# A change to a kernel

A Trainium2 kernel in raw Bass. Each change is traced through the code before it is run; then its result is given, and at the end why.

## The inputs

From the reference program:

~~~python
kernel_name = 'mk_early_fusion_d1_tok_img768_r4_c4f79b'
~~~

The reference program's inputs, by name, type and shape:

~~~text
x: float32 [4, 3, 96, 96]
txt: float32 [4, 512, 192]
L0_tok_curve: int32 [256, 2]
L0_tok_proj_w: float32 [192, 3]
L0_tok_proj_b: float32 [192]
L0_attn_Wq: float32 [192, 768]
L0_attn_Wk: float32 [192, 768]
L0_attn_Wv: float32 [192, 384]
L0_attn_Wg: float32 [192, 384]
L0_attn_Wo: float32 [384, 192]
L0_attn_gn_weight: float32 [384]
L0_attn_gn_bias: float32 [384]
L0_ffn_P: float32 [8, 192, 16]
L0_ffn_C: float32 [8, 64, 16]
L0_ffn_W1: float32 [8, 64, 16, 32]
L0_ffn_b1: float32 [8, 64, 32]
L0_ffn_W2: float32 [8, 64, 32, 16]
L0_ffn_b2: float32 [8, 64, 16]
L0_ffn_G1: float32 [128, 64]
L0_ffn_g1b: float32 [64]
L0_ffn_G2: float32 [64, 192]
L0_ffn_g2b: float32 [192]
~~~

## The kernel

This version passes the check below. Parts that the changes do not touch are left out, as marked.

~~~python
from contextlib import ExitStack
import concourse.bass as bass
from concourse import mybir
F32 = mybir.dt.float32
BF16 = mybir.dt.bfloat16
I32 = mybir.dt.int32
ALU = mybir.AluOpType
ACT = mybir.ActivationFunctionType
AXX = mybir.AxisListType.X
P = 128
B, CIN, IMG = 4, 3, 96
NPATCH, TXT, D = 256, 512, 192
D2 = D - P
T = NPATCH + TXT
CH = T // P
TILES = B * CH
PAIRS = TILES // 2
H, DQK, DV = 6, 128, 64
QK = H * DQK
HV = H * DV
VP = HV // P
S, R, M, TOPK, HID, GH = 8, 16, 64, 4, 32, 64
BLK = 512
NBLK = B * T // BLK
# ... lines 25 to 34 stand in the diff
def ds(start, size):
    return bass.ds(start, size)
def fused_layer(nc, t):
    out = t["out"]
# ... lines 39 to 45 stand in the diff
        def sb(name, shape, dt=F32):
            return alloc(ctx, name, shape, dt)
# ... lines 48 to 50 left out
        ident = sb("ident", [P, P])
        act_carrier = sb("act_carrier", [P, 1])
# ... lines 53 to 57 left out
        lns = sb("lns", [P, 4, TILES + 2])
        with ExitStack() as region:
# ... lines 60 to 68 stand in the diff
            taken = alloc(region, "taken", [P, S, M])
            wn = alloc(region, "wn", [P, S, M])
        gap = ctx.enter_context(nc.sbuf_tensor("region_one", [P, 2 * TILES * VP * P], F32))
        with ExitStack() as region:
# ... lines 73 to 99 left out
            pixT = alloc(region, "pixT", [B * CIN + 1, 2, P])
            wblk = alloc(region, "wblk", [B * CIN + 1, B * D])
# ... lines 102 to 108 stand in the diff
        g1 = sb("g1", [P, 2, GH])
        g1b = sb("g1b", [GH, 1])
        g2 = sb("g2", [GH + 1, D])
        uT = sb("uT", [GH + 1, BLK])
        wo = sb("wo", [P, VP, D])
        gnw = sb("gnw", [P, VP])
        gnb = sb("gnb", [P, VP])
        gmv = sb("gmv", [P, B, VP, 2])
# ... lines 117 to 136 stand in the diff
        def bank(n, a=0, b=512, p0=0, p1=P):
            return ps[p0:p1, n * 512 + a:n * 512 + b]
        block = ctx.enter_context(nc.Block())
        names = ("ld_img ld_text ld_attn ld_late ld_w1 ld_scr st_w1 st_z hot seen picked_s pix_t pixt_s img image "
                 "st1 ln_var ln_std xn_d xn_t xn_e "
                 "q0 q1 k0 k1 v0 v1 g0 g1s rq0 rq1 rk0 rk1 ve0 ve1 ge0 ge1 aq0 aq1 ak0 ak1 tq0 tq1 tk0 tk1 "
# ... lines 143 to 159 stand in the diff
            sp.dma_start(curve_n[:, :, :], t["curve"].rearrange("(n p) c -> p n c", p=P)).then_inc(s["ld_img"], 16)
            sp.dma_start(iota_p[:, :], t["iota_p"]).then_inc(s["ld_img"], 16)
# ... lines 162 to 165 left out
            sp.dma_start(ident[:, :], t["ident"]).then_inc(s["ld_img"], 16)
            for b in range(B):
                first = 12 * (b // 2) + 4 + b % 2
# ... lines 169 to 184 left out
            for dst, src in ((gnw[:, :], t["gnw"]), (gnb[:, :], t["gnb"]),
# ... lines 186 to 189 left out
                sp.dma_start(dst, src).then_inc(s["ld_late"], 16)
            sp.wait_ge(s["st_w1"], 96)
            for n, k in enumerate((0, 1, 0, 2, 0, 1)):
                sp.dma_start(w1st[R * n:R * n + R, :, :],
                             w1_parts[k].rearrange("(s r) n -> r s n", r=R)).then_inc(s["ld_scr"], 16)
            for k in range(3):
                sp.dma_start(w1st[96 + k:97 + k, :, :],
# ... lines 197 to 256 stand in the diff
            pe.wait_ge(s["ld_img"], 16 * 7)
            pe.wait_ge(s["hot"], 1)
            for n in range(2):
                for k in range(3):
                    mm = pe.matmul(bank(3 * n + k, 0, 384), row_hot[:, n * P:n * P + P],
# ... lines 262 to 264 left out
            for n in range(2):
                mm = pe.transpose(bank(6, n * P, n * P + P, 0, B * CIN + 1), pix[:, n, :], ident[:, :])
# ... lines 267 to 373 left out
            with pe.Fori(0, NBLK) as k:
                for x in range(4):
                    pe.wait_ge(s["yg_d"], k * 4 + x + 1)
                    pe.wait_ge(s["res"], LENT + k * 4)
                    for g in range(VP):
                        mm = pe.matmul(bank(2 + x, 0, D), yg[:, x, g, :], wo[:, g, :], start=(g == 0), stop=(g == VP - 1))
                    mm.then_inc(s["wo_s"], 1)
            def turn_x2(i):
                pe.wait_ge(s["x2_d"], i + 1)
                pe.wait_ge(s["x2_e"], LENT + i)
                for n in range(4):
                    pe.transpose(bank(4, n * P, n * P + P), x2[:, n, 0:P], ident[:, :])
                    mm = pe.transpose(bank(5, n * P, n * P + P, 0, D2), x2[:, n, P:D], ident[:, :])
                mm.then_inc(s["x2_t"], 1)
            def project_z(i):
                pe.wait_ge(s["x2_e"], LENT + i + 1)
# ... lines 390 to 492 stand in the diff
            act.copy(w1p[:, 0, :], w1f)
            act.copy(b1p[:, 0, :], b1f).then_inc(s["b_hi"], 1)
            act.wait_ge(s["pix_t"], 1)
            act.copy(pixT[:, :, :], bank(6, 0, 2 * P, 0, B * CIN + 1).rearrange("p (n t) -> p n t", n=2)).then_inc(s["pixt_s"], 1)
            act.wait_ge(s["img"], 1)
            for n in range(2):
                for k in range(2):
                    mm = act.copy(h[:, 12 * k + 2 * n:12 * k + 2 * n + 2, :],
# ... lines 501 to 551 left out
            def x2_out(i):
# ... lines 553 to 555 left out
                act.copy(x2T[0:D2, 1, :], bank(5, 0, 512, 0, D2)).then_inc(s["x2_e"], 1)
            def z_out(i):
                act.wait_ge(s["z_s"], LENT + i + 1)
                act.wait_ge(s["st_z"], LENT + 16 * i)
                act.copy(zT[:, ds(i * BLK, BLK)], bank(6))
                act.copy(zp[:, 0, :], bank(6)).then_inc(s["z_hi"], 1)
# ... lines 562 to 616 stand in the diff
            def link(ins):
                links[0] += 1
# ... lines 619 to 657 left out
            dve.tensor_tensor(b1p[:, 2, :], b1f, b1p[:, 1, :], ALU.subtract).then_inc(s["w1_lo"], 1)
# ... lines 659 to 754 left out
            with dve.Fori(0, NBLK) as k:
# ... lines 756 to 763 left out
                    dve.tensor_tensor(hx, bank(2 + x, 0, D), hx, ALU.add).then_inc(s["res"], 1)
                dve.wait_ge(s["res"], LENT + k * 4 + 4)
# ... lines 766 to 768 left out
                ins.then_inc(s["st1"], 1)
            dve.wait_ge(s["st1"], TILES + PAIRS + NBLK)
# ... lines 771 to 778 stand in the diff
                dve.wait_ge(s["x2_t"], LENT + i)
                for n in range(4):
# ... lines 781 to 784 left out
            def z_rest(i):
                dve.wait_ge(s["z_hi"], i + 1)
                dve.wait_ge(s["z_lo"], LENT + i)
                dve.tensor_tensor(zr[:, :], bank(6), zp[:, 0, :], ALU.subtract).then_inc(s["z_r"], 1)
            def z_low(i):
# ... lines 790 to 802 stand in the diff
                if g0 == 0:
                    dve.wait_ge(s["s_copied"], tile + 1)
                    dve.wait_ge(s["p_dist"], LENT + tile)
                    dve.wait_ge(s["p_taken"], LENT + tile)
                    carry_waits()
                for g in range(g0, g1):
                    ins = dve.max(top8[:, g, :], sc[:, g, 0:M])
                if g1 < S:
                    return
                ins.then_inc(s["t_top"], 1)
                dve.wait_ge(s["t_top"], tile * 3 + 1)
                dve.tensor_copy(top4[:, :, :], top8[:, :, 0:TOPK]).then_inc(s["t_top"], 1)
                dve.wait_ge(s["t_top"], tile * 3 + 2)
                dve.memset(top8[:, :, TOPK:8], FILLER).then_inc(s["t_top"], 1)
            def mark(tile, g0, g1):
                if g0 == 0:
                    dve.wait_ge(s["t_top"], tile * 3 + 3)
                    carry_waits()
                for g in range(g0, g1):
                    ins = dve.match_replace(mr[:, g, :], top8[:, g, :], sc[:, g, :], TAKEN)
                if g1 == S:
                    ins.then_inc(s["t_mr"], 1)
            def normaliser(tile):
                dve.wait_ge(s["e_done"], tile + 1)
                dve.wait_ge(s["p_w"], LENT + tile)
                dve.tensor_reduce(norm[:, 0, :], dist[:, S * M:].rearrange("p (s k) -> p s k", k=TOPK), AXX,
                                  ALU.add).then_inc(s["n_done"], 1)
                dve.wait_ge(s["n_done"], LENT + tile * 3 + 1)
                dve.tensor_scalar(norm[:, 0, :], norm[:, 0, :], -TAKEN, None, ALU.mult).then_inc(s["n_done"], 1)
                dve.wait_ge(s["n_done"], LENT + tile * 3 + 2)
                dve.reciprocal(norm[:, 1, :], norm[:, 0, :]).then_inc(s["n_done"], 1)
            x2_make(0)
            dve.memset(zst[96:99, :, :, :], 1.0).then_inc(s["ready"], 1)
# ... lines 836 to 891 stand in the diff
                pool.nop().then_inc(s[n], LENT)
            with pool.Fori(0, PAIRS) as k:
                for x in range(2):
                    for kind, what in enumerate("qk"):
                        n = 2 * x + kind
                        pool.wait_ge(s[f"r{what}{x}"], k + 1)
                        pool.tensor_tensor(t1[:, n, :, :].rearrange("p h d -> p (h d)"),
# ... lines 899 to 905 stand in the diff
                pool.wait_ge(s["s_copied"], tile + 1)
                pool.tensor_tensor(dist[:, 0:S * M].rearrange("p (s m) -> p s m", m=M), sc[:, :, 0:M],
# ... lines 908 to 933 stand in the diff
    return v.rearrange("p (o q d) -> p o q d", o=1, q=1).to_broadcast([v.shape[0], n, m, v.shape[1]])
def _last(v, n):
# ... lines 936 to 944 stand in the diff
    half = DQK // 2
    inv = 1.0 / 10000.0 ** (np.arange(half) / half)
# ... lines 947 to 955 left out
    row = (1 - gamma[:, None] ** (pos[None, :] + 1)) / (1 - gamma[:, None])
# ... lines 957 to 959 left out
    sel = np.zeros((3, 32, 8, 4, HID))
# ... lines 961 to 964 left out
    return {"rope": rope.astype(f), "oscale": osc.astype(f), "vscale": vsc.astype(f),
            "causal": np.triu(np.ones((P, P))).astype(f), "ident": np.eye(P, dtype=f),
            "sel": sel.reshape(96, 2, BLK).astype(f), "halves": halves.astype(f),
            "iota_p": np.arange(P, dtype=f)[:, None], "iota_x": np.tile(np.arange(IMG, dtype=f), (P, 1))}
def layouts(i):
# ... lines 970 to 973 left out
    for b in range(B):
        wblk[CIN * b:CIN * b + CIN, D * b:D * b + D] = g["L0_tok_proj_w"].T
        wblk[B * CIN, D * b:D * b + D] = g["L0_tok_proj_b"]
# ... lines 977 to 987 stand in the diff
        "x": g["x"], "txt": g["txt"], "curve": g["L0_tok_curve"], "wblk": wblk,
        "wcat": np.concatenate([g["L0_attn_Wq"], g["L0_attn_Wk"], g["L0_attn_Wv"], g["L0_attn_Wg"]], 1),
# ... lines 990 to 997 stand in the diff
    import concourse.bacc as bacc
# ... lines 999 to 1010 left out
~~~

## The check

Each version is built for the chip and then run in the instruction-level simulator with its race detector on. The run must end, and the outputs must be finite and agree with the reference within bounds. A version can fail by a data race, a semaphore race, a deadlock, NaN or inf, wrong values, a read of memory that it has not written, or a refusal by the build. The simulator fills memory that was never written with NaN and refuses most reads of bytes that still belong to an earlier tile.

## Change 1, to the kernel above

~~~diff
--- before.py
+++ after.py
@@ -25,10 +25,9 @@
 NIT = NBLK * 4
 LEAD = 5
 LENT = 1
-UNITS = 32
 RING = 16
-AHEAD = 6
-ABANK, WBANK, TURNS = 0, 3, 3
+GROUPS = NIT * 8
+JBANK, TBANK, WBANK, YBANK = 2, 4, 5, 7
 TAKEN = -2.0 ** 100
 FILLER = -2.0 ** 101
 EPS = 1e-5
@@ -39,7 +38,8 @@
     w1_parts = nc.dram_tensor("w1_parts", (3, P, M * HID), BF16, kind="Internal").ap()
     b1_parts = nc.dram_tensor("b1_parts", (3, P, P), BF16, kind="Internal").ap()
     z_parts = nc.dram_tensor("z_parts", (3, P, B * T), BF16, kind="Internal").ap()
-    w_parts = nc.dram_tensor("w_parts", (3, S * M, B * T), BF16, kind="Internal").ap()
+    w_parts = nc.dram_tensor("w_parts", (3, S * M // 2, B * T), BF16, kind="Internal").ap()
+    w_rows = nc.dram_tensor("w_rows", (2, M, NBLK, 2, BLK), F32, kind="Internal").ap()
     with ExitStack() as ctx:
         def alloc(stack, name, shape, dt=F32):
             return stack.enter_context(nc.sbuf_tensor(name, shape, dt))
@@ -60,9 +60,11 @@
             oT = alloc(region, "oT", [P, TILES, VP, P])
             gate = alloc(region, "gate", [P, TILES, VP, P])
         with ExitStack() as region:
-            ysum = alloc(region, "ysum", [P, 13, BLK])
+            ysum = alloc(region, "ysum", [P, 2 * NBLK, BLK])
             zst = alloc(region, "zst", [P, 2, 4, BLK], BF16)
-            wst = alloc(region, "wst", [P, 2, 4, BLK], BF16)
+            wst = alloc(region, "wst", [P, 2, 2, BLK], BF16)
+            wbc = alloc(region, "wbc", [P, 4, 2, BLK])
+            wT_odd = alloc(region, "wT_odd", [P, 4, BLK])
             sc = alloc(region, "sc", [P, S, M + 4])
             mr = alloc(region, "mr", [P, S, M + 4])
             dist = alloc(region, "dist", [P, S * M + S * TOPK])
@@ -102,7 +104,7 @@
         w1st = sb("w1st", [P, S, M * HID], BF16)
         zT = sb("zT", [P, B * T])
         w2cur = sb("w2cur", [P, 8, 4, 32])
-        b2w = sb("b2w", [P, 4, P])
+        b2w = sb("b2w", [P, S, 32])
         sel = sb("sel", [96, 8, P], BF16)
         cblk = sb("cblk", [P, S * M])
         pw = sb("pw", [P, 2, P])
@@ -117,20 +119,19 @@
         gtmp = sb("gtmp", [P, 6, B, VP])
         gscale = sb("gscale", [P, B, VP])
         gbias = sb("gbias", [P, B, VP])
-        yg = sb("yg", [P, 4, VP, P])
-        zcur = sb("zcur", [P, P])
         carrier = sb("carrier", [P, 1])
         top8 = sb("top8", [P, S, 8])
         top4 = sb("top4", [P, S, TOPK])
         norm = sb("norm", [P, 2, S])
-        wp = sb("wp", [P, 3, 4, P], BF16)
-        wr = sb("wr", [P, 4, P])
-        wT = sb("wT", [P, 4, P])
+        wp = sb("wp", [P, 3, 2, P], BF16)
+        wr = sb("wr", [P, 2, P])
+        wT_even = sb("wT_even", [P, 4, BLK])
         with ExitStack() as region:
             zp = alloc(region, "zp", [P, 3, BLK], BF16)
             zr = alloc(region, "zr", [P, BLK])
             x2 = alloc(region, "x2", [P, 4, D])
             x2T = alloc(region, "x2T", [P, 2, BLK])
+            yg = alloc(region, "yg", [P, 4, VP, P])
         ring = sb("ring", [P, RING, BLK])
         del gap
         ps = ctx.enter_context(nc.psum_tensor("ps", [P, 8 * 512], F32))
@@ -143,17 +144,25 @@
                  "eq0 eq1 ek0 ek1 sc0 sc1 m0 m1 st0s st1s o0 o1 oe0 oe1 se0 se1 reset dchain "
                  "gn_in gn_m gn_dev gn_v gn_std gn_done yn yg_d wo_s res "
                  "x2_d x2_t x2_e z_s z_hi z_r z_mid z_lo b_hi b_r b_mid "
-                 "a_full a_free w_full w_free w2_done y_kept zc s_full s_copied t_top t_mr p_dist p_taken e_done "
-                 "n_done p_em p_w t_full hi_done r_done mid_done lo_done w_stored stack w2_lo w2_hi wT_done b2_full y_begun sel_cast "
-                 "ready cleared w1_lo fin_y fin_u fin_g fin_o fin_h stored").split()
+                 "w_stored r_stored zst_ld wst_ld spread0 spread1 spread2 spread3 w2_lo w2_hi s_full s_copied t_full wT_done "
+                 "t_top t_mr p_dist p_taken e_done n_done p_em p_w hi_done r_done mid_done lo_done sel_cast "
+                 "duo_full duo_gelu duo_w duo_done two_full two_gelu two_done tri_full tri_gelu tri_done "
+                 "second_done y_kept u_full u_done o_full "
+                 "ready w1_lo fin_h stored").split()
         s = {n: sem(n) for n in names}
-        lent = ("oe0 se0 oe1 se1 m0 m1 o0 o1 aq0 aq1 ak0 ak1 x2_e x2_t z_s res wo_s y_begun "
-                "t_mr p_dist p_taken b2_full w_stored st_z fin_o fin_h s_full p_w lo_done t_full p_em n_done w2_done y_kept w_full xn_t z_r z_lo").split()
+        lent = ("oe0 se0 oe1 se1 m0 m1 o0 o1 aq0 aq1 ak0 ak1 x2_e x2_t z_s res wo_s "
+                "t_mr p_dist p_taken st_z p_w lo_done p_em n_done xn_t z_r z_lo").split()
         def attention_over(eng):
             for n in ("oe0", "oe1", "se0", "se1", "ge0", "ge1", "xn_e"):
                 eng.wait_ge(s[n], PAIRS + (n == "xn_e") + LENT * (n in lent))
         def settle(eng):
             eng.wait_ge(s["ready"], 1)
+        def gates_of(tile):
+            blk, col = divmod(tile, 4)
+            return (wT_odd if blk % 2 else wT_even)[:, :, col * P:col * P + P]
+        def place(g):
+            i, n = divmod(g, 8)
+            return i, n, i // 4, (i // 2) % 2, i % 2
         @block.sync
         def _(sp):
             sp.dma_start(curve_bc[:, :, :], _bcast(t["curve"], IMG)).then_inc(s["ld_img"], 16)
@@ -197,60 +206,88 @@
                              b1_parts[k].rearrange("(o s a) n -> o s (a n)", o=1, s=S)).then_inc(s["ld_scr"], 16)
             def store_z(i):
                 sp.wait_ge(s["z_lo"], LENT + i + 1)
-                sp.dma_start(z_parts[:, :, ds(i * BLK, BLK)].rearrange("k p n -> p k n"),
+                sp.dma_start(z_parts[:, :, i * BLK:i * BLK + BLK].rearrange("k p n -> p k n"),
                              zp[:, :, :]).then_inc(s["st_z"], 16)
+            def store_rows(tile):
+                sp.wait_ge(s["wT_done"], tile + 1)
+                blk, col = divmod(tile, 4)
+                for jj in range(2):
+                    sp.dma_start(w_rows[:, :, blk, jj, col * P:col * P + P].rearrange("a m n -> m a n"),
+                                 gates_of(tile)[M * jj:M * jj + M, 1:4:2, :]).then_inc(s["r_stored"], 16)
             def store_gates(tile):
                 sp.wait_ge(s["lo_done"], LENT + tile + 1)
                 for k in range(3):
-                    sp.dma_start(w_parts[k, :, ds(tile * P, P)].rearrange("(g p) n -> p g n", p=P),
+                    sp.dma_start(w_parts[k, :, tile * P:tile * P + P].rearrange("(g p) n -> p g n", p=P),
                                  wp[:, k, :, :]).then_inc(s["w_stored"], 16)
-            def load_stack(i, par, blk, a, kt):
+            def load_z(m):
+                blk, a = divmod(m, 2)
+                if m >= 2:
+                    sp.wait_ge(s["tri_full"], 16 * (m - 1))
                 for n, k in enumerate((0, 0, 1, 0, 2, 1)):
-                    sp.dma_start(zst[R * n:R * n + R, ds(par, 1), :, :].rearrange("p o j n -> p (o j) n"),
-                                 z_parts[k, ds(a * (4 * R), 4 * R), ds(blk * BLK, BLK)]
-                                 .rearrange("(j r) n -> r j n", r=R)).then_inc(s["stack"], 16)
+                    sp.dma_start(zst[R * n:R * n + R, m % 2, :, :],
+                                 z_parts[k, a * (4 * R):a * (4 * R) + 4 * R, blk * BLK:blk * BLK + BLK]
+                                 .rearrange("(j r) n -> r j n", r=R)).then_inc(s["zst_ld"], 16)
+            def load_gates(i):
+                _, _, blk, a, kt = place(8 * i)
+                sp.wait_ge(s["w_stored"], 48 * min(TILES, 4 * blk + 4))
+                if i >= 2:
+                    sp.wait_ge(s["duo_w"], 8 * (i - 1))
                 for k in range(3):
-                    sp.dma_start(wst[32 * k:32 * k + 32, ds(par, 1), :, :].rearrange("p o j n -> p (o j) n"),
-                                 _gate_rows(w_parts, k, a, kt, blk)).then_inc(s["stack"], 16)
-            def load_w2(i, combo, half):
+                    row = w_parts[k, a * P:a * P + P, blk * BLK:blk * BLK + BLK]
+                    sp.dma_start(wst[32 * k:32 * k + 32, i % 2, :, :],
+                                 row.rearrange("(j e m) n -> e m j n", j=2, e=2)[kt]).then_inc(s["wst_ld"], 16)
+            def load_w2(i, half):
+                if i > 0:
+                    sp.wait_ge(s["second_done"], 8 * (i - 1) + 4 * half + 4)
                 sp.dma_start(w2cur[:, 4 * half:4 * half + 4, :, :].rearrange("p q j r -> p (q j r)"),
-                             t["w2"][ds(combo, 1), :, 512 * half:512 * half + 512]
-                             .rearrange("o p n -> (o p) n")).then_inc(s["w2_hi" if half else "w2_lo"], 16)
+                             t["w2"][i % 4, :, 512 * half:512 * half + 512]).then_inc(s["w2_hi" if half else "w2_lo"], 16)
+            def spread(g):
+                i, n, blk, a, kt = place(g)
+                sp.wait_ge(s["r_stored"], 32 * (4 * blk + 4))
+                if g >= 4:
+                    sp.wait_ge(s["two_done"], g - 3)
+                    sp.wait_ge(s["tri_done"], g - 3)
+                m = 32 * kt + 4 * n
+                sp.dma_start(wbc[:, g % 4, :, :].rearrange("p j n -> p (j n)"),
+                             w_rows[a, m:m + 4, blk, :, :].rearrange("m j n -> m (j n)")
+                             .rearrange("(o m) n -> o m n", o=1).to_broadcast([HID, 4, 2 * BLK])).then_inc(s[f"spread{g % 4}"], 16)
+            def store_out(blk):
+                sp.wait_ge(s["fin_h"], blk + 1)
+                for x in range(2):
+                    sp.dma_start(out[2 * (blk // 3) + x, (blk % 3) * 2 * P:(blk % 3) * 2 * P + 2 * P, :]
+                                 .rearrange("(k p) e -> p k e", p=P),
+                                 h[:, blk * 4 + x:blk * 4 + 4:2, :]).then_inc(s["stored"], 16)
             store_z(0)
-            with sp.Fori(0, LEAD) as i:
+            for i in range(LEAD):
                 store_z(i + 1)
+                store_rows(i)
                 store_gates(i)
             sp.wait_ge(s["st_z"], LENT + 16 * NBLK)
-            sp.wait_ge(s["w_stored"], LENT + 48 * LEAD)
-            sp.wait_ge(s["cleared"], 1)
-            load_stack(0, 0, 0, 0, 0)
-            load_w2(0, 0, 0)
-            def step(i, gates, last=False):
-                sp.wait_ge(s["w2_done"], LENT + 8 * i + 1)
-                load_w2(i, i % 4, 1)
-                if last:
-                    return
-                sp.wait_ge(s["w_full"], LENT + UNITS * i)
-                sp.wait_ge(s["stack"], 144 * (i + 1))
-                sp.wait_ge(s["w_stored"], LENT + gates)
-                n = i + 1
-                load_stack(n, n % 2, n // 4, (n // 2) % 2, n % 2)
-                sp.wait_ge(s["w2_done"], LENT + 8 * i + 5)
-                load_w2(n, n % 4, 0)
-            with sp.Fori(0, NIT - LEAD) as i:
-                step(i, 48 * (i + LEAD))
-                store_gates(i + LEAD)
-            with sp.Fori(NIT - LEAD, NIT - 1) as i:
-                step(i, 48 * TILES)
-            step(NIT - 1, 48 * TILES, last=True)
-            with sp.Fori(0, 2) as bb:
-                with sp.Fori(0, 3) as cb:
-                    blk = bb * 3 + cb
-                    sp.wait_ge(s["fin_h"], LENT + blk + 1)
-                    for x in range(2):
-                        sp.dma_start(out[ds(bb * 2 + x, 1), ds(cb * 2 * P, 2 * P), :]
-                                     .rearrange("o (k p) e -> p (o k) e", p=P),
-                                     h[:, ds(blk * 4 + x, 3), :][:, 0:3:2, :]).then_inc(s["stored"], 16)
+            load_z(0)
+            load_gates(0)
+            load_w2(0, 0)
+            load_w2(0, 1)
+            for g in range(3):
+                spread(g)
+            for g in range(GROUPS):
+                i, n = divmod(g, 8)
+                tile = i - 1 + LEAD
+                if g + 3 < GROUPS:
+                    spread(g + 3)
+                if n == 1 and i > 0:
+                    load_w2(i, 1)
+                if n == 2 and LEAD <= tile < TILES:
+                    store_rows(tile)
+                if n == 4 and LEAD <= tile < TILES:
+                    store_gates(tile)
+                if n == 5 and i % 2 == 0 and i + 2 < NIT:
+                    load_z(i // 2 + 1)
+                if n == 6 and i + 1 < NIT:
+                    load_w2(i + 1, 0)
+                    load_gates(i + 1)
+                if n == 7 and i % 4 == 0 and i > 0:
+                    store_out(i // 4 - 1)
+            store_out(NBLK - 1)
             sp.wait_ge(s["stored"], 16 * 2 * NBLK)
         @block.tensor
         def _(pe):
@@ -390,103 +427,127 @@
                 pe.wait_ge(s["z_r"], LENT + i)
                 pe.matmul(bank(6), pw[:, 0, :], x2T[:, 0, :], start=True, stop=False)
                 pe.matmul(bank(6), pw[0:D2, 1, :], x2T[0:D2, 1, :], start=False, stop=True).then_inc(s["z_s"], 1)
-            def scores(tile):
-                pe.wait_ge(s["y_begun"], LENT + tile)
-                pe.wait_ge(s["zc"], tile + 1)
-                pe.matmul(bank(7), zcur[:, :], cblk[:, :], start=True, stop=True).then_inc(s["s_full"], 1)
-            def turn_gates(tile):
+            def scores(tile, to):
+                mm = pe.matmul(bank(to), zT[:, tile * P:tile * P + P], cblk[:, :], start=True, stop=True)
+                mm.then_inc(s["s_full"], 1)
+            def turn_gates(tile, to):
                 pe.wait_ge(s["p_w"], LENT + tile + 1)
                 for g in range(4):
-                    mm = pe.transpose(bank(7, g * P, g * P + P),
+                    mm = pe.transpose(bank(to, g * P, g * P + P),
                                       wn[:, 2 * g:2 * g + 2, :].rearrange("p s m -> p (s m)"), ident[:, :])
                 mm.then_inc(s["t_full"], 1)
-            def gated_b2(tile):
-                pe.wait_ge(s["wT_done"], tile + 1)
-                for a in range(2):
-                    for g in range(2):
-                        mm = pe.matmul(bank(7, a * P, a * P + P), b2w[:, 2 * a + g, :], wT[:, 2 * a + g, :],
-                                       start=(g == 0), stop=(g == 1))
-                mm.then_inc(s["b2_full"], 1)
             turn_x2(0)
             project_z(0)
-            with pe.Fori(0, LEAD) as i:
-                scores(i)
+            for i in range(LEAD):
+                pe.wait_ge(s["z_hi"], i // 4 + 1)
+                pe.wait_ge(s["wT_done"], i)
+                scores(i, 7)
                 turn_x2(i + 1)
                 project_z(i + 1)
-                turn_gates(i)
-                gated_b2(i)
-            pe.wait_ge(s["cleared"], 1)
+                pe.wait_ge(s["s_copied"], i + 1)
+                turn_gates(i, 7)
+            pe.wait_ge(s["wT_done"], LEAD)
             pe.wait_ge(s["z_r"], LENT + NBLK)
+            pe.wait_ge(s["z_hi"], NBLK)
             pe.wait_ge(s["sel_cast"], 1)
-            pe.matmul(bank(6), ring[:, RING - 1, 0:P], ring[:, RING - 1, :], start=True, stop=True)
             pe.wait_ge(s["ld_scr"], 16 * 9)
-            w1flat = w1st[:, :, :].rearrange("p s n -> p (s n)")
-            zflat = zst[:, :, :, :].rearrange("p a j n -> p (a j n)")
-            wflat = wst[:, :, :, :].rearrange("p a j n -> p (a j n)")
-            def turn_short(v):
-                return 1 if v < UNITS % TURNS else 0
-            def first(i, u):
-                m = i + 1 if u >= UNITS else i
-                v = u % UNITS
-                n, j = v // 4, v % 4
-                if v == 0:
-                    pe.wait_ge(s["stack"], 144 * (m + 1))
-                pe.wait_ge(s["a_free"], UNITS * i + u + 1 + turn_short(v))
-                base = ((m // 2) % 2) * (4 * M * HID) + (m % 2) * (32 * HID)
-                pe.matmul(bank(ABANK + v % TURNS), w1flat[0:99, ds(base + (j * (M * HID) + n * P), P)],
-                          zflat[0:99, ds((m % 2) * (4 * BLK) + j * BLK, BLK)],
-                          start=True, stop=True).then_inc(s["a_full"], 1)
-            def second(n, wait):
-                pe.wait_ge(s["w_free"], wait + TURNS)
+            def first(g, j):
+                i, n, blk, a, kt = place(g)
+                to = (0, 1, JBANK + g % 2, TBANK)[j]
+                col = kt * (32 * HID) + n * P
+                return pe.matmul(bank(to), w1st[0:99, 4 * a + j, col:col + P], zst[0:99, (i // 2) % 2, j, :],
+                                 start=True, stop=True)
+            def duo_firsts(g):
+                if g % 16 == 0:
+                    pe.wait_ge(s["zst_ld"], 96 * (g // 16 + 1))
+                if g > 0:
+                    pe.wait_ge(s["duo_gelu"], g)
+                first(g, 0)
+                first(g, 1).then_inc(s["duo_full"], 1)
+            def two_first(g):
+                if g >= 2:
+                    pe.wait_ge(s["two_done"], g - 1)
+                first(g, 2).then_inc(s["two_full"], 1)
+            def tri_first(g):
+                i, n, blk, a, kt = place(g)
+                if g > 0:
+                    pe.wait_ge(s["tri_gelu"], g)
+                if n == 0 and i + LEAD < TILES:
+                    scores(i + LEAD, TBANK)
+                    pe.wait_ge(s["s_copied"], i + LEAD + 1)
+                if n == 1 and i > 0 and i - 1 + LEAD < TILES:
+                    turn_gates(i - 1 + LEAD, TBANK)
+                    pe.wait_ge(s["wT_done"], i + LEAD)
+                if n == 5 and i % 4 == 0 and i > 0:
+                    first_final(i // 4 - 1, TBANK)
+                    pe.wait_ge(s["u_done"], i // 4)
+                first(g, 3).then_inc(s["tri_full"], 1)
+            def duo_gates(g):
+                i, n, blk, a, kt = place(g)
+                if n == 0:
+                    pe.wait_ge(s["wst_ld"], 48 * (i + 1))
+                if g > 0:
+                    pe.wait_ge(s["duo_done"], g)
+                for j in range(2):
+                    mm = pe.matmul(bank(WBANK + j), sel[:, n, :], wst[0:96, i % 2, j, :], start=True, stop=True)
+                mm.then_inc(s["duo_w"], 1)
+            def second(g):
+                i, n, blk, a, kt = place(g)
+                if n == 0:
+                    pe.wait_ge(s["w2_lo"], 16 * (i + 1))
+                if n == 4:
+                    pe.wait_ge(s["w2_hi"], 16 * (i + 1))
+                if n == 0 and kt == 0:
+                    pe.wait_ge(s["wT_done"], 4 * blk + 4)
+                    if g > 0:
+                        pe.wait_ge(s["y_kept"], g // 16)
+                    rows = wT_odd if blk % 2 else wT_even
+                    for j in range(4):
+                        pe.matmul(bank(YBANK, 0, 512, 32 * j, 32 * j + 32), b2w[:, 4 * a + j, :],
+                                  rows[:, 2 * a + j // 2, :], start=True, stop=False, skip_group_check=True)
+                pe.wait_ge(s["duo_done"], g + 1)
+                pe.wait_ge(s["two_done"], g + 1)
+                pe.wait_ge(s["tri_done"], g + 1)
                 for j in range(4):
-                    mm = pe.matmul(bank(6, 0, 512, 32 * j, 32 * j + 32), w2cur[:, n, j, :], ring[:, (4 * n + j) % RING, :],
-                                   start=(n == 0), stop=(n == 7), skip_group_check=True)
-                mm.then_inc(s["w2_done"], 1)
-                return mm
-            def iteration(i, prep, last=False):
-                for n in range(8):
-                    for j in range(4):
-                        u = 4 * n + j
-                        pe.wait_ge(s["w_free"], UNITS * i + u + 1 + turn_short(u))
-                        pe.matmul(bank(WBANK + u % TURNS), sel[:, n, :],
-                                  wflat[0:96, ds((i % 2) * (4 * BLK) + j * BLK, BLK)],
-                                  start=True, stop=True).then_inc(s["w_full"], 1)
-                        if not last or u + AHEAD < UNITS:
-                            first(i, u + AHEAD)
-                    if n == 0:
-                        second(7, UNITS * i)
-                    else:
-                        if n == 1:
-                            pe.wait_ge(s["y_kept"], LENT + i + 1)
-                            pe.wait_ge(s["w2_lo"], 16 * (i + 1))
-                        if n == 5:
-                            pe.wait_ge(s["w2_hi"], 16 * (i + 1))
-                        second(n - 1, UNITS * i + 4 * n)
-                    if prep and n == 0:
-                        scores(i + LEAD)
-                    if prep and n == 5:
-                        turn_gates(i + LEAD)
-                    if prep and n == 6:
-                        gated_b2(i + LEAD)
-            for u in range(AHEAD):
-                first(0, u)
-            with pe.Fori(0, NIT - LEAD) as i:
-                iteration(i, True)
-            with pe.Fori(NIT - LEAD, NIT - 1) as i:
-                iteration(i, False)
-            iteration(NIT - 1, False, last=True)
-            second(7, UNITS * NIT)
-            with pe.Fori(0, NBLK) as i:
-                pe.wait_ge(s["fin_y"], i + 1)
+                    mm = pe.matmul(bank(YBANK, 0, 512, 32 * j, 32 * j + 32), w2cur[:, n, j, :],
+                                   ring[:, (4 * g + j) % RING, :],
+                                   start=False, stop=(n == 7 and kt == 1), skip_group_check=True)
+                mm.then_inc(s["second_done"], 1)
+            def first_final(blk, to):
+                pe.wait_ge(s["y_kept"], 2 * blk + 2)
                 for a in range(2):
-                    mm = pe.matmul(bank(0, 0, 512, 0, GH), g1[:, a, :], ysum[:, ds(i * 2 + a + 1, 1), :]
-                                   .rearrange("p o n -> p (o n)"), start=(a == 0), stop=(a == 1))
-                mm.then_inc(s["fin_u"], 1)
-                pe.wait_ge(s["fin_g"], i + 1)
-                pe.wait_ge(s["fin_h"], LENT + i)
+                    mm = pe.matmul(bank(to, 0, 512, 0, GH), g1[:, a, :], ysum[:, 2 * blk + a, :],
+                                   start=(a == 0), stop=(a == 1))
+                mm.then_inc(s["u_full"], 1)
+            def second_final(blk):
+                pe.wait_ge(s["u_done"], blk + 1)
                 for n in range(4):
-                    mm = pe.matmul(bank(1 + n, 0, D), uT[:, n * P:n * P + P], g2[:, :], start=True, stop=True)
-                mm.then_inc(s["fin_o"], 1)
+                    mm = pe.matmul(bank(WBANK + n // 2, (n % 2) * D, (n % 2) * D + D), uT[:, n * P:n * P + P], g2[:, :],
+                                   start=True, stop=True)
+                mm.then_inc(s["o_full"], 1)
+            duo_firsts(0)
+            duo_gates(0)
+            two_first(0)
+            tri_first(0)
+            for g in range(GROUPS):
+                i, n = divmod(g, 8)
+                if g + 1 < GROUPS:
+                    duo_firsts(g + 1)
+                if g >= 2:
+                    second(g - 2)
+                if n == 7 and i % 4 == 0 and i > 0:
+                    pe.wait_ge(s["duo_done"], g + 1)
+                    second_final(i // 4 - 1)
+                    pe.wait_ge(s["fin_h"], i // 4)
+                if g + 1 < GROUPS:
+                    duo_gates(g + 1)
+                    two_first(g + 1)
+                    tri_first(g + 1)
+            second(GROUPS - 2)
+            second(GROUPS - 1)
+            pe.wait_ge(s["tri_gelu"], GROUPS)
+            first_final(NBLK - 1, TBANK)
+            second_final(NBLK - 1)
         @block.scalar
         def _(act):
             act.wait_ge(s["ld_w1"], 32)
@@ -562,55 +623,65 @@
             def z_mid(i):
                 act.wait_ge(s["z_r"], LENT + i + 1)
                 act.copy(zp[:, 1, :], zr[:, :]).then_inc(s["z_mid"], 1)
-            def copy_scores(tile):
-                act.wait_ge(s["s_full"], LENT + tile + 1)
+            def copy_scores(tile, at):
+                act.wait_ge(s["s_full"], tile + 1)
                 act.wait_ge(s["p_taken"], LENT + tile)
                 act.wait_ge(s["p_dist"], LENT + tile)
-                act.copy(sc[:, :, 0:M], bank(7).rearrange("p (s m) -> p s m", m=M)).then_inc(s["s_copied"], 1)
+                act.copy(sc[:, :, 0:M], bank(at).rearrange("p (s m) -> p s m", m=M)).then_inc(s["s_copied"], 1)
             def exps(tile):
                 act.wait_ge(s["p_dist"], LENT + tile + 1)
                 act.activation(dist[:, :], dist[:, :], ACT.Exp).then_inc(s["e_done"], 1)
-            def high_part(tile):
-                act.wait_ge(s["t_full"], LENT + tile + 1)
-                act.wait_ge(s["w_stored"], LENT + 48 * tile)
-                act.copy(wp[:, 0, :, :].rearrange("p g n -> p (g n)"), bank(7)).then_inc(s["hi_done"], 1)
-                act.wait_ge(s["b2_full"], LENT + tile)
-                act.copy(wT[:, :, :].rearrange("p g n -> p (g n)"), bank(7)).then_inc(s["wT_done"], 1)
+            def keep_gates(tile, at):
+                act.wait_ge(s["t_full"], tile + 1)
+                if tile >= 8:
+                    act.wait_ge(s["r_stored"], 32 * (tile - 7))
+                    act.wait_ge(s["lo_done"], LENT + tile - 7)
+                act.copy(gates_of(tile), bank(at).rearrange("p (g n) -> p g n", g=4)).then_inc(s["wT_done"], 1)
             x2_out(0)
             z_out(0)
             z_mid(0)
             act.wait_ge(s["ready"], 1)
             act.activation(act_carrier[:, :], ident[:, 0:1], ACT.Exp)
-            with act.Fori(0, LEAD) as i:
-                copy_scores(i)
+            for i in range(LEAD):
+                copy_scores(i, 7)
                 x2_out(i + 1)
                 z_out(i + 1)
                 exps(i)
                 z_mid(i + 1)
-                high_part(i)
-            def iteration(i, prep):
-                for n in range(8):
-                    for j in range(4):
-                        u = 4 * n + j
-                        act.wait_ge(s["a_full"], UNITS * i + u + 1)
-                        act.activation(ring[:, u % RING, :], bank(ABANK + u % TURNS), ACT.Gelu_apprx_tanh).then_inc(s["a_free"], 1)
-                        if prep and u == 9:
-                            copy_scores(i + LEAD)
-                        if prep and u == 19:
-                            exps(i + LEAD)
-                        if prep and u == 29:
-                            high_part(i + LEAD)
-            act.wait_ge(s["cleared"], 1)
-            act.activation(act_carrier[:, :], ident[:, 0:1], ACT.Gelu_apprx_tanh).then_inc(s["a_free"], TURNS)
-            with act.Fori(0, NIT - LEAD) as i:
-                iteration(i, True)
-            with act.Fori(NIT - LEAD, NIT) as i:
-                iteration(i, False)
-            with act.Fori(0, NBLK) as i:
-                act.wait_ge(s["fin_u"], i + 1)
-                act.wait_ge(s["fin_o"], LENT + i)
-                act.activation(uT[0:GH, :], bank(0, 0, 512, 0, GH), ACT.Gelu_apprx_tanh,
-                               bias=g1b[:, :]).then_inc(s["fin_g"], 1)
+                keep_gates(i, 7)
+            def keep_y(m):
+                act.wait_ge(s["second_done"], 16 * m + 16)
+                act.copy(ysum[:, m, :], bank(YBANK)).then_inc(s["y_kept"], 1)
+            def final_gelu(blk, at):
+                act.wait_ge(s["u_full"], blk + 1)
+                if blk > 0:
+                    act.wait_ge(s["o_full"], blk)
+                act.activation(uT[0:GH, :], bank(at, 0, 512, 0, GH), ACT.Gelu_apprx_tanh,
+                               bias=g1b[:, :]).then_inc(s["u_done"], 1)
+            act.wait_ge(s["st_z"], LENT + 16 * NBLK)
+            act.wait_ge(s["sel_cast"], 1)
+            for g in range(GROUPS):
+                i, n = divmod(g, 8)
+                slot = (4 * g) % RING
+                act.wait_ge(s["duo_full"], g + 1)
+                act.activation(ring[:, slot:slot + 2, :].rearrange("p a n -> p (a n)"), ps[:, 0:2 * BLK],
+                               ACT.Gelu_apprx_tanh).then_inc(s["duo_gelu"], 1)
+                if g >= 18 and g % 16 == 2:
+                    keep_y(g // 16 - 1)
+                act.wait_ge(s["two_full"], g + 1)
+                act.activation(bank(JBANK + g % 2), bank(JBANK + g % 2), ACT.Gelu_apprx_tanh).then_inc(s["two_gelu"], 1)
+                if n == 0 and i + LEAD < TILES:
+                    copy_scores(i + LEAD, TBANK)
+                if n == 1 and i > 0 and i - 1 + LEAD < TILES:
+                    keep_gates(i - 1 + LEAD, TBANK)
+                if n == 5 and i % 4 == 0 and i > 0:
+                    final_gelu(i // 4 - 1, TBANK)
+                act.wait_ge(s["tri_full"], g + 1)
+                act.activation(ring[:, slot + 3, :], bank(TBANK), ACT.Gelu_apprx_tanh).then_inc(s["tri_gelu"], 1)
+                if n == 3 and i + LEAD < TILES:
+                    exps(i + LEAD)
+            keep_y(2 * NBLK - 1)
+            final_gelu(NBLK - 1, TBANK)
         @block.vector
         def _(dve):
             links = [0]
@@ -771,8 +842,6 @@
             dve.wait_ge(s["dchain"], links[0])
             moments(2, 0)
             dve.wait_ge(s["yg_d"], TILES)
-            dve.memset(ysum[:, 0, :], 0.0)
-            dve.memset(w2cur[:, 7, :, :], 0.0)
             dve.memset(uT[:, :], 1.0)
             dve.memset(sc[:, :, M:M + 4], FILLER)
             def x2_make(i):
@@ -790,13 +859,6 @@
                 dve.wait_ge(s["z_mid"], i + 1)
                 dve.wait_ge(s["z_r"], LENT + i + 1)
                 dve.tensor_tensor(zp[:, 2, :], zr[:, :], zp[:, 1, :], ALU.subtract).then_inc(s["z_lo"], 1)
-            def begin_sums(tile, blk, col):
-                dve.wait_ge(s["b2_full"], LENT + tile + 1)
-                dve.tensor_copy(ysum[:, ds(blk * 2 + 1, 2), ds(col, P)],
-                         bank(7, 0, 2 * P).rearrange("p (a n) -> p a n", a=2)).then_inc(s["y_begun"], 1)
-            def place_z(tile):
-                dve.wait_ge(s["s_full"], LENT + tile)
-                dve.tensor_copy(zcur[:, :], zT[:, ds(tile * P, P)]).then_inc(s["zc"], 1)
             def carry_waits():
                 dve.memset(carrier[:, :], 0.0)
             def largest(tile, g0, g1):
@@ -836,56 +898,40 @@
             z_rest(0)
             z_low(0)
             dve.wait_ge(s["ready"], 1)
-            with dve.Fori(0, LEAD) as i:
-                place_z(i)
+            for i in range(LEAD):
                 x2_make(i + 1)
                 largest(i, 0, S)
                 mark(i, 0, S)
                 z_rest(i + 1)
                 normaliser(i)
                 z_low(i + 1)
-                begin_sums(i, i // 4, (i % 4) * P)
-            dve.wait_ge(s["st_z"], LENT + 16 * NBLK)
-            dve.memset(ring[:, RING - 4:RING, :], 0.0).then_inc(s["cleared"], 1)
-            def keep_sums(i, slot, begun):
-                dve.wait_ge(s["w2_done"], LENT + 8 * i + 1)
-                dve.wait_ge(s["y_kept"], LENT + i)
-                dve.wait_ge(s["y_begun"], LENT + begun)
-                v = ysum[:, slot, :].rearrange("p o n -> p (o n)")
-                dve.tensor_tensor(v, bank(6), v, ALU.add).then_inc(s["y_kept"], 1)
-            def iteration(i, prep):
-                for n in range(8):
-                    for j in range(4):
-                        u = 4 * n + j
-                        dve.wait_ge(s["a_free"], UNITS * i + u + 1 + TURNS)
-                        dve.wait_ge(s["w_full"], LENT + UNITS * i + u + 1)
-                        dve.tensor_tensor(ring[:, u % RING, :], bank(WBANK + u % TURNS), ring[:, u % RING, :],
-                                          ALU.mult).then_inc(s["w_free"], 1)
-                        if prep and u == 0:
-                            place_z(i + LEAD)
-                        if prep and u in (9, 10):
-                            largest(i + LEAD, 4 * (u - 9), 4 * (u - 8))
-                        if prep and u in (12, 13):
-                            mark(i + LEAD, 4 * (u - 12), 4 * (u - 11))
-                        if prep and u == 17:
-                            normaliser(i + LEAD)
-                        if prep and u == 29:
-                            begin_sums(i + LEAD, (i + LEAD) // 4, ((i + LEAD) % 4) * P)
-                    if n == 0:
-                        keep_sums(i, ds((i + 1) // 2, 1), i + LEAD - 1 if prep else TILES)
-            dve.memset(carrier[:, :], 0.0).then_inc(s["w_free"], TURNS)
-            with dve.Fori(0, NIT - LEAD) as i:
-                iteration(i, True)
-            with dve.Fori(NIT - LEAD, NIT) as i:
-                iteration(i, False)
-            keep_sums(NIT, slice(12, 13), TILES)
-            dve.wait_ge(s["y_kept"], LENT + NIT + 1)
-            dve.memset(carrier[:, :], 0.0).then_inc(s["fin_y"], NBLK)
-            with dve.Fori(0, NBLK) as i:
-                dve.wait_ge(s["fin_o"], LENT + i + 1)
-                v = h[:, ds(i * 4, 4), :]
-                src = ps[:, 512:5 * 512].rearrange("p (n f) -> p n f", n=4)[:, :, 0:D]
-                dve.tensor_tensor(v, src, v, ALU.add).then_inc(s["fin_h"], 1)
+            def finish(blk):
+                dve.wait_ge(s["o_full"], blk + 1)
+                v = h[:, 4 * blk:4 * blk + 4, :].rearrange("p (k q) e -> p k (q e)", k=2)
+                o = ps[:, WBANK * 512:WBANK * 512 + 1024].rearrange("p (k f) -> p k f", k=2)[:, :, 0:2 * D]
+                dve.tensor_tensor(v, o, v, ALU.add).then_inc(s["fin_h"], 1)
+            for g in range(GROUPS):
+                i, n = divmod(g, 8)
+                slot = (4 * g) % RING
+                tile = i + LEAD
+                dve.wait_ge(s["duo_gelu"], g + 1)
+                dve.wait_ge(s["duo_w"], g + 1)
+                v = ring[:, slot:slot + 2, :].rearrange("p a n -> p (a n)")
+                dve.tensor_tensor(v, ps[:, WBANK * 512:WBANK * 512 + 1024], v, ALU.mult).then_inc(s["duo_done"], 1)
+                if n == 7 and i % 4 == 0 and i > 0:
+                    finish(i // 4 - 1)
+                dve.wait_ge(s["two_gelu"], g + 1)
+                dve.wait_ge(s[f"spread{g % 4}"], 16 * (g // 4 + 1))
+                dve.tensor_tensor(ring[:, slot + 2, :], bank(JBANK + g % 2), wbc[:, g % 4, 0, :],
+                                  ALU.mult).then_inc(s["two_done"], 1)
+                if tile < TILES:
+                    if n < 2:
+                        largest(tile, 4 * n, 4 * n + 4)
+                    if n in (2, 3, 4):
+                        mark(tile, 3 * (n - 2), min(S, 3 * (n - 1)))
+                    if n == 5:
+                        normaliser(tile)
+            finish(NBLK - 1)
         @block.gpsimd
         def _(pool):
             for n in lent:
@@ -899,7 +945,7 @@
                                            t1[:, n, :, :].rearrange("p h d -> p (h d)"),
                                            t2[:, n, :, :].rearrange("p h d -> p (h d)"),
                                            ALU.add).then_inc(s[f"a{what}{x}"], 1)
-            def gates(tile):
+            def distances(tile):
                 pool.wait_ge(s["p_em"], LENT + tile)
                 pool.wait_ge(s["n_done"], LENT + tile * 3)
                 pool.wait_ge(s["t_top"], tile * 3 + 3)
@@ -908,26 +954,61 @@
                                    _last(top4[:, :, 0], M), ALU.subtract)
                 pool.tensor_tensor(dist[:, S * M:].rearrange("p (s k) -> p s k", k=TOPK), top4[:, :, :],
                                    _last(top4[:, :, 0], TOPK), ALU.subtract).then_inc(s["p_dist"], 1)
+            def chosen(tile):
                 pool.wait_ge(s["t_mr"], LENT + tile + 1)
+                pool.wait_ge(s["p_w"], LENT + tile)
                 pool.tensor_tensor(taken[:, :, :], sc[:, :, 0:M], mr[:, :, 0:M], ALU.subtract).then_inc(s["p_taken"], 1)
+            def chosen_exps(tile):
                 pool.wait_ge(s["p_taken"], LENT + tile + 1)
                 pool.wait_ge(s["e_done"], tile + 1)
-                pool.wait_ge(s["t_full"], LENT + tile)
                 pool.tensor_tensor(taken[:, :, :], dist[:, 0:S * M].rearrange("p (s m) -> p s m", m=M),
                                    taken[:, :, :], ALU.mult).then_inc(s["p_em"], 1)
+            def weights(tile):
                 pool.wait_ge(s["p_em"], LENT + tile + 1)
                 pool.wait_ge(s["n_done"], LENT + tile * 3 + 3)
+                if tile > 0:
+                    pool.wait_ge(s["t_full"], tile)
                 pool.tensor_tensor(wn[:, :, :], taken[:, :, :], _last(norm[:, 1, :], M), ALU.mult).then_inc(s["p_w"], 1)
+            def high_part(tile):
                 pool.wait_ge(s["wT_done"], tile + 1)
-                pool.tensor_tensor(wr[:, :, :], wT[:, :, :], wp[:, 0, :, :], ALU.subtract).then_inc(s["r_done"], 1)
-                settle(pool)
+                if tile > 0:
+                    pool.wait_ge(s["w_stored"], 48 * tile)
+                pool.tensor_copy(wp[:, 0, :, :], gates_of(tile)[:, 0:4:2, :]).then_inc(s["hi_done"], 1)
+                pool.wait_ge(s["hi_done"], tile + 1)
+                pool.tensor_tensor(wr[:, :, :], gates_of(tile)[:, 0:4:2, :], wp[:, 0, :, :], ALU.subtract).then_inc(s["r_done"], 1)
+            def low_parts(tile):
                 pool.wait_ge(s["r_done"], tile + 1)
                 pool.tensor_copy(wp[:, 1, :, :], wr[:, :, :]).then_inc(s["mid_done"], 1)
                 pool.wait_ge(s["mid_done"], tile + 1)
                 pool.tensor_tensor(wp[:, 2, :, :], wr[:, :, :], wp[:, 1, :, :], ALU.subtract).then_inc(s["lo_done"], 1)
             pool.wait_ge(s["ready"], 1)
-            with pool.Fori(0, TILES) as i:
-                gates(i)
+            for tile in range(LEAD):
+                distances(tile)
+                chosen(tile)
+                chosen_exps(tile)
+                weights(tile)
+                high_part(tile)
+                low_parts(tile)
+            for g in range(GROUPS):
+                i, n = divmod(g, 8)
+                tile = i + LEAD
+                slot = (4 * g + 3) % RING
+                pool.wait_ge(s["tri_gelu"], g + 1)
+                pool.wait_ge(s[f"spread{g % 4}"], 16 * (g // 4 + 1))
+                pool.tensor_tensor(ring[:, slot, :], ring[:, slot, :], wbc[:, g % 4, 1, :], ALU.mult).then_inc(s["tri_done"], 1)
+                if LEAD < tile <= TILES and n == 1:
+                    high_part(tile - 1)
+                if LEAD < tile <= TILES and n == 2:
+                    low_parts(tile - 1)
+                if tile < TILES:
+                    if n == 1:
+                        distances(tile)
+                    if n == 4:
+                        chosen(tile)
+                    if n == 5:
+                        chosen_exps(tile)
+                    if n == 6:
+                        weights(tile)
 def _mid(v, n):
     return v.rearrange("p (o d) -> p o d", o=1).to_broadcast([v.shape[0], n, v.shape[1]])
 def _mid2(v, n, m):
@@ -936,9 +1017,6 @@
     return v.rearrange("p (d o) -> p d o", o=1).to_broadcast([v.shape[0], v.shape[1], n])
 def _bcast(v, n):
     return v.rearrange("(o n) c -> o n c", o=1).to_broadcast([n, v.shape[0], v.shape[1]])
-def _gate_rows(w_parts, k, a, kt, blk):
-    v = w_parts[k, :, ds(blk * BLK, BLK)].rearrange("(a j e m) n -> a e m j n", a=2, j=4, e=2)
-    return v[ds(a, 1), ds(kt, 1)].rearrange("a e m j n -> (a e m) j n")
 def constants():
     import numpy as np
     pos = np.arange(T, dtype=np.float64)
@@ -977,11 +1055,21 @@
     cblk = np.zeros((S, R, S, M), f)
     for k in range(S):
         cblk[k, :, k, :] = g["L0_ffn_C"][k].T
-    w2 = np.zeros((2, 2, 4, HID, 8, 4, 32), f)
-    w2[..., 0:R] = g["L0_ffn_W2"].reshape(2, 4, 2, 8, 4, HID, R).transpose(0, 2, 4, 5, 3, 1, 6)
-    b2 = np.zeros((2, M, 4, 4, 32), f)
+    w2 = np.zeros((2, 2, 8, 4, P, 32), f)
     for k in range(S):
-        b2[k % 2, :, k // 2, k % 4, 0:R] = g["L0_ffn_b2"][k]
+        v = g["L0_ffn_W2"][k].reshape(2, 8, 4, HID, R)
+        if k % 4 >= 2:
+            v = v.transpose(0, 1, 3, 2, 4)
+        w2[k // 4, :, :, k % 4, :, 0:R] = v.reshape(2, 8, P, R)
+    w2 = w2.transpose(0, 1, 4, 2, 3, 5)
+    w1 = g["L0_ffn_W1"].transpose(0, 2, 1, 3).copy()
+    b1 = g["L0_ffn_b1"].copy()
+    for k in (2, 3, 6, 7):
+        w1[k] = w1[k].reshape(R, M // 4, 4, HID).transpose(0, 1, 3, 2).reshape(R, M, HID)
+        b1[k] = b1[k].reshape(M // 4, 4, HID).transpose(0, 2, 1).reshape(M, HID)
+    b2 = np.zeros((2, M, S, 32), f)
+    for k in range(S):
+        b2[k % 2, :, k, 0:R] = g["L0_ffn_b2"][k]
     g1 = np.zeros((4, 32, 2, GH), f)
     g1[:, 0:R] = g["L0_ffn_G1"].reshape(2, 4, R, GH).transpose(1, 2, 0, 3)
     return {
@@ -990,8 +1078,8 @@
         "wo": g["L0_attn_Wo"], "gnw": g["L0_attn_gn_weight"].reshape(VP, P).T,
         "gnb": g["L0_attn_gn_bias"].reshape(VP, P).T,
         "pw": g["L0_ffn_P"].transpose(1, 0, 2).reshape(D, S * R), "cblk": cblk.reshape(P, S * M),
-        "w1": g["L0_ffn_W1"].transpose(0, 2, 1, 3).reshape(P, M * HID), "b1": g["L0_ffn_b1"].reshape(P, P),
-        "w2": w2.reshape(4, P, 1024), "b2": b2.reshape(P, 4, P), "g1": g1.reshape(P, 2, GH),
+        "w1": w1.reshape(P, M * HID), "b1": b1.reshape(P, P),
+        "w2": w2.reshape(4, P, 1024), "b2": b2.reshape(P, S, 32), "g1": g1.reshape(P, 2, GH),
         "g1b": g["L0_ffn_g1b"].reshape(GH, 1), "g2": np.concatenate([g["L0_ffn_G2"], g["L0_ffn_g2b"][None]], 0),
     }
 def kernel(**inputs):
~~~

### Trace

1. Hunks in order.
 - Constants: UNITS, AHEAD and TURNS go. GROUPS = 24*8 = 192; banks JBANK 2/3, TBANK 4, WBANK 5/6, YBANK 7.
 - DRAM: `w_parts` is halved; `w_rows` is new.
 - SBUF: `ysum` 13 to 12, `wst` halved, `wbc` and `wT_odd` new in the region; `b2w` reshaped, `zcur` gone, `wp`/`wr` halved, `wT` becomes `wT_even`, `yg` moves under `ring`.
 - Semaphores: new names (`r_stored`, `zst_ld`, `wst_ld`, `spread0..3`, `duo_*`, `two_*`, `tri_*` and others); `lent` is shortened.
 - SP: `store_rows`, `load_z`, `load_gates`, `spread` and `store_out` in an unrolled loop.
 - PE: group schedule with `duo_firsts`, `two_first`, `tri_first`, `second` and finals.
 - ACT: paired GELU, in-place PSUM GELU, `keep_gates`, `keep_y`.
 - DVE: paired multiply, `finish`. Pool: tri multiply and split gate steps.
 - Host: `w1`, `b1`, `w2`, `b2` relaid.

2. Space. The first region holds two times 24*3*128*4 = 73728 bytes. The second is ysum 24576 + zst 8192 + wst 4096 + wbc 16384 + wT_odd 8192 + sc, mr, dist 2176 each + taken, wn 2048 each = 72064. It fits. The region under `ring` is 3072+2048+3072+4096+6144 = 18432, below 32768. The remaining static buffers shrink only in total, since `yg` moves under `ring`; `wT_even` is larger than `wT`.

3. Ring reuse. ACT writes slot (4g)%16 after `duo_full` g+1. PE issues `duo_firsts(g)` in trip g-1, after `second(g-4)` in trip g-2. The Trainium skill states that matmuls start and complete in program order, so that semaphore covers the old reader. For g=4, `second(0)` runs in trip 2 and `duo_firsts(4)` in trip 3. Slots +2 and +3 hang on later PE matmuls. Closed.

4. PSUM banks. Banks 0/1 are rewritten after `duo_gelu` g. Banks 2/3 alternate, and `two_first(g)` waits `two_done` g-1, which covers group g-2. Bank 4 waits `tri_gelu` g; scores, gates and final use it with `s_copied`, `wT_done` and `u_done` in between. Banks 5/6 wait `duo_done` g; `second_final` waits `duo_done` g+1, and `fin_h` precedes the next gates. No two engines meet on a bank.

5. Bank 7. At g=32 `second` waits `y_kept` 2. ACT reaches `keep_y(1)` at g=34 after `second_done` 32, which comes from `second(31)` in PE trip 33. PE runs `second(32)` in trip 34, after `duo_firsts(35)`, whose wait `duo_gelu` 35 is met before `keep_y(1)`. There is no cycle. The four b2 matmuls start in four different quadrants, so their clears do not meet. The later ones use `start=False`.

6. Tile preparation, i=0, tile=5: scores at group 0, `s_copied` 6, `largest` at 0 and 1, `distances` at 1, mark 0..3, 3..6, 6..8 at 2..4, exps at 3, chosen 4, normaliser 5, weights 6. Then i=1: turn at group 9, `wT_done` 6 = i+LEAD, `store_rows(5)` at n=2, high part at 1, low parts at 2, `store_gates(5)` at 4. Each wait names an earlier producer, and the counts agree.

7. Gate buffers. `keep_gates(8)` at g=33 overwrites tile 0 in `wT_even`. The last b2 reader of block 0 is `second(16)`, earlier on PE than the transpose behind `t_full` 9. Pool readers are covered by `lo_done`. Closed.

8. Legality and layout. DVE takes one PSUM input plus one SBUF input; Pool touches SBUF only. `wbc` gets 32*4 = 128 rows with p = hid*4 + m, matching `w1` relaid for k in 2,3,6,7 and the matching `w2` transpose. The b2 row half k%2 matches `rows[:, 2*a + j // 2, :]`. Whether the DMA builder takes [128, 1024] against [32, 4, 1024] is not shown.

9. DMA counts. `spread{g % 4}`: `spread(g+4)` waits `two_done` and `tri_done` g+1, so one DMA is in flight per semaphore. `zst_ld`: `load_z(1)` comes at trip 5, after `spread(4)` waited `two_done` 1, hence after PE passed 96. `wst_ld`, `w2_lo` and `w2_hi` are likewise settled before their next increments.

10. `w_stored` at `load_gates(0)`: wait 48*4 = 192 with five stores issued (240). Can store 4 fill the count? `high_part(4)` waits `w_stored` 192 before `lo_done`, and `store_gates(4)` is issued only after that. So 192 is reached by stores 0..3 alone.

11. `r_stored`, same question. `store_rows(tile)` waits only `wT_done` tile+1, then issues two DMAs of 16. The lead loop issues tiles 0..4, a total of 160. Then `spread(0)` runs `sp.wait_ge(s["r_stored"], 32 * (4 * blk + 4))`, a wait for 128. Does anything make the first 128 land before tile 4's two DMAs are issued? `wT_done` 5 needs `t_full` 5 and `p_w`. That chain touches `w_stored`, whose DMAs are different ones. `keep_gates` waits on `r_stored` only for tile >= 8. Waiting `st_z` and `w_stored` does not name these DMAs.

12. So up to ten DMAs share one semaphore, and 128 of 160 can be made of partial counts. The Trainium skill's DMA page says exactly this: each engine posts its own +1, completion is not FIFO per issuing engine, and a later DMA's increments can fill the count for an earlier one. `spread(0)` then reads `w_rows` of block 0, perhaps before tile 3 has landed. The wait can be met by different increments.

13. Later `r_stored` waits. `spread(32)` is issued at g=29 (i=3, n=5); stores issued reach tile i+4 = 7, total 256, and the wait is 256. It closes, as every later block does. `keep_gates(8)` waits 32 and `keep_gates(12)`, at g=65, waits 160, after SP already held 128 and 256 respectively and passed it on through the spreads. Only block 0 is off, because LEAD = 5 exceeds the four tiles of a block.

14. End: `keep_y(11)` waits `second_done` 192; `first_final(5)` waits `y_kept` 12; `finish(5)` gives `fin_h` 6; `stored` reaches 192 = 16*2*6. It ends.

15. Weighing. Banks, ring slots, space and schedule close. The one open place is the wait for 128 on `r_stored` with 160 issued and nothing ordering the last 32 after it. It is present on every schedule, since SP issues all five before it waits, though whether values suffer depends on timing. The forecast is a semaphore race at `spread(0)`. The residual doubt is whether the detector takes DMAs of one queue as finishing in order.

Verdict before the run: it fails with a semaphore race (chance of passing: 32 in 100).

### Result

The version passed the check. It also gave the right result on a Trainium2 chip.

## Why change 1 passed

A near version failed with a semaphore race:

~~~text
SemaphoreRace: DVE (I-7801) waits for semaphore $188 spread >= 16, which can be met by SP (I-168) (incremented it to 16) and also by SP (I-174) (incremented it to 64): on hardware the wait may pass after either.
~~~

From that version to this one:

~~~diff
--- before.py
+++ after.py
@@ -145,5 +145,5 @@
                  "gn_in gn_m gn_dev gn_v gn_std gn_done yn yg_d wo_s res "
                  "x2_d x2_t x2_e z_s z_hi z_r z_mid z_lo b_hi b_r b_mid "
-                 "w_stored r_stored zst_ld wst_ld spread w2_lo w2_hi s_full s_copied t_full wT_done "
+                 "w_stored r_stored zst_ld wst_ld spread0 spread1 spread2 spread3 w2_lo w2_hi s_full s_copied t_full wT_done "
                  "t_top t_mr p_dist p_taken e_done n_done p_em p_w hi_done r_done mid_done lo_done sel_cast "
                  "duo_full duo_gelu duo_w duo_done two_full two_gelu two_done tri_full tri_gelu tri_done "
@@ -251,5 +251,5 @@
                 sp.dma_start(wbc[:, g % 4, :, :].rearrange("p j n -> p (j n)"),
                              w_rows[a, m:m + 4, blk, :, :].rearrange("m j n -> m (j n)")
-                             .rearrange("(o m) n -> o m n", o=1).to_broadcast([HID, 4, 2 * BLK])).then_inc(s["spread"], 16)
+                             .rearrange("(o m) n -> o m n", o=1).to_broadcast([HID, 4, 2 * BLK])).then_inc(s[f"spread{g % 4}"], 16)
             def store_out(blk):
                 sp.wait_ge(s["fin_h"], blk + 1)
@@ -922,5 +922,5 @@
                     finish(i // 4 - 1)
                 dve.wait_ge(s["two_gelu"], g + 1)
-                dve.wait_ge(s["spread"], 16 * (g + 1))
+                dve.wait_ge(s[f"spread{g % 4}"], 16 * (g // 4 + 1))
                 dve.tensor_tensor(ring[:, slot + 2, :], bank(JBANK + g % 2), wbc[:, g % 4, 0, :],
                                   ALU.mult).then_inc(s["two_done"], 1)
@@ -995,5 +995,5 @@
                 slot = (4 * g + 3) % RING
                 pool.wait_ge(s["tri_gelu"], g + 1)
-                pool.wait_ge(s["spread"], 16 * (g + 1))
+                pool.wait_ge(s[f"spread{g % 4}"], 16 * (g // 4 + 1))
                 pool.tensor_tensor(ring[:, slot, :], ring[:, slot, :], wbc[:, g % 4, 1, :], ALU.mult).then_inc(s["tri_done"], 1)
                 if LEAD < tile <= TILES and n == 1:
~~~

The near version kept every broadcast on one counter. SP issues `spread(0)` to `spread(2)`, then `spread(3)` in its first trip, so four DMAs are in flight while DVE waits for 16. The message names two of them, which bring the counter to 16 and to 64. By the Trainium skill's DMA page, partial increments of several DMAs can make up 16 before the first has landed, so `wbc` slot 0 could be read stale.

Here `.then_inc(s[f"spread{g % 4}"], 16)` gives each slot its own counter. `spread(g)` first waits `two_done` and `tri_done` for g-3, so both readers of that slot have passed their wait before its next increment.

`r_stored`, which the trace blamed, is likely safe through an indirect order. Before `spread(0)`, `load_gates(0)` waits `w_stored` for 192, and `high_part(4)` keeps store 4 out of that count. `store_gates(3)` follows `store_rows(3)` on SP. Their slowest dimensions, 128 and 64, both give 16 engines. The page says a completion increment is a strongly ordered write that lands after every earlier write from its engine, so the rows of tile 3 have landed by then. That the checker reasons this way is not shown.

The trace in hindsight. The forecast was wrong. Steps 11 and 12 went wrong. Step 11 dismissed the `w_stored` wait because it "touches `w_stored`, whose DMAs are different ones", and step 12 concluded that `w_rows` might be read before tile 3 landed. It was assumed, unchecked, that one DMA's completion says nothing about an earlier DMA on the same engines. The printed order `store_rows(i)` then `store_gates(i)`, the two shapes with 16 engines each, and `load_gates(0)` ahead of `spread(0)`, joined to the page's rule on strongly ordered increments, would have shown the order. Step 10 had already proved that 192 means stores 0 to 3 alone.

The five row stores do share one counter, and no wait on it before `spread(0)` names them singly, so the suspicion was fair; the consequence drawn was not. Step 13's "Only block 0 is off" and step 15's "nothing ordering the last 32 after it", taken as a race on every schedule, fall with it. Step 9 closed the real risk, the spread counters, correctly.

To carry over. When several in-flight DMAs share a semaphore, check whether an earlier wait on the same issuer already covers them through a later DMA of that issuer on the same set of engines, and give rotating buffers one counter per slot where another engine waits on each and a later increment is ordered neither after that wait nor after the increments it counts.
